# A change to a kernel

A Trainium2 kernel in Tile for eight cores. Each change is traced through the code before it is run; then its result is given, and at the end why.

## The inputs

From the reference program:

~~~python
kernel_name = 'mk_macaron_d2_jaxref_r8_be6ae6'
~~~

The reference program's inputs, by name, type and shape, before any split over the cores:

~~~text
L0_attn_x: bfloat16 [16, 512, 128]
L0_attn_WQ: bfloat16 [128, 128]
L0_attn_WK: bfloat16 [128, 128]
L0_attn_WV: bfloat16 [128, 128]
L0_ffn_Wg: bfloat16 [128, 8]
L0_ffn_bg: bfloat16 [8]
L0_ffn_W1: bfloat16 [8, 128, 512]
L0_ffn_b1: bfloat16 [8, 512]
L0_ffn_W2: bfloat16 [8, 512, 128]
L0_ffn_b2: bfloat16 [8, 128]
L1_attn_W_in: bfloat16 [512, 128]
L1_attn_conv_w1: bfloat16 [256, 4]
L1_attn_conv_b1: bfloat16 [256]
L1_attn_conv_w2: bfloat16 [256, 4]
L1_attn_conv_b2: bfloat16 [256]
L1_attn_conv_gates: bfloat16 [2]
L1_attn_W_x: bfloat16 [96, 256]
L1_attn_W_dt: bfloat16 [256, 64]
L1_attn_b_dt: bfloat16 [256]
L1_attn_A_log: bfloat16 [256, 16]
L1_attn_D_param: bfloat16 [256]
L1_attn_W_out: bfloat16 [128, 256]
L1_ffn_gate_w: bfloat16 [128, 8]
L1_ffn_w1: bfloat16 [8, 128, 512]
L1_ffn_b1: bfloat16 [8, 512]
L1_ffn_w2: bfloat16 [8, 512, 128]
L1_ffn_b2: bfloat16 [8, 128]
L1_ffn_gamma: bfloat16 [128]
L1_ffn_beta: bfloat16 [128]
~~~

## The kernel

This version passes the check below.

~~~python
import concourse.bass as bass
import concourse.tile as tile
from concourse import mybir
from concourse.masks import make_identity
A = mybir.AluOpType
F = mybir.ActivationFunctionType
AX = mybir.AxisListType
BF = mybir.dt.bfloat16
FH = mybir.dt.float16
F32 = mybir.dt.float32
I32 = mybir.dt.int32
U32 = mybir.dt.uint32
CAP = 2458.0
EPS = 1e-5
NEG = -1.0e30
ALL = [list(range(8))]
def input_shard_spec():
    return {"L0_attn_x": (("core_a", "core_b", "hbm"), None, None)}
def kernel(tc, ins, outs):
    from contextlib import ExitStack
    nc = tc.nc
    V, S, G, PE, SP = nc.vector, nc.scalar, nc.gpsimd, nc.tensor, nc.sync
    out = outs[0]
    es = ExitStack()
    with es:
        cst = es.enter_context(tc.sbuf_pool(name="cst", bufs=1))
        wk = es.enter_context(tc.sbuf_pool(name="wk", bufs=2))
        w1p = es.enter_context(tc.sbuf_pool(name="w1p", bufs=1))
        htp = es.enter_context(tc.sbuf_pool(name="htp", bufs=6))
        f2p = es.enter_context(tc.sbuf_pool(name="f2p", bufs=5))
        hp = es.enter_context(tc.sbuf_pool(name="hp", bufs=3))
        hcp = es.enter_context(tc.sbuf_pool(name="hcp", bufs=2))
        dap = es.enter_context(tc.sbuf_pool(name="dap", bufs=8))
        ygp = es.enter_context(tc.sbuf_pool(name="ygp", bufs=2))
        mm = es.enter_context(tc.psum_pool(name="mm", bufs=2))
        yp = es.enter_context(tc.psum_pool(name="yp", bufs=2))
        ap_ = es.enter_context(tc.psum_pool(name="ac", bufs=2))
        mp = es.enter_context(tc.psum_pool(name="mp", bufs=2))
        dram = es.enter_context(tc.tile_pool(name="dr", bufs=1, space=bass.MemoryType.DRAM))
        pid = V.partition_id()
        xin = ins["L0_attn_x"]
        xb = [w1p.tile([128, 4, 128], BF, name=f"xk0{h}") for h in range(2)]
        for h in range(2):
            SP.dma_start(out=xb[h][:], in_=xin[h, :, :].rearrange("(p j) d -> p j d", j=4))
        def load(name, shape, ap, dt=BF):
            t = cst.tile(shape, dt, name=name)
            SP.dma_start(out=t[:], in_=ap)
            return t
        Wg0b = load("Wg0b", [128, 8], ins["L0_ffn_Wg"][:, :])
        bg0b = load("bg0b", [128, 8], ins["L0_ffn_bg"][:].partition_broadcast(128))
        W1 = [None, None]
        W2 = [None, None]
        b1b = [None, None]
        b2r = [None, None]
        def load_moe(i, pre, w1, b1, w2, b2):
            W1[i] = cst.tile([128, 8, 512], BF, name=f"W1_{i}")
            W2[i] = cst.tile([128, 8, 4, 128], BF, name=f"W2_{i}")
            b1b[i] = load(f"b1b{i}", [128, 8, 4], ins[b1][:, :].rearrange("e (p c) -> p e c", c=4))
            b2r[i] = cst.tile([32, 4, 128], BF, name=f"b2r{i}")
            G.memset(b2r[i][:], 0.0)
            for q in range(4):
                SP.dma_start(out=W1[i][:, 2 * q : 2 * q + 2, :], in_=ins[w1][2 * q : 2 * q + 2, :, :].rearrange("e d f -> d e f"))
                SP.dma_start(out=W2[i][:, 2 * q : 2 * q + 2, :, :], in_=ins[w2][2 * q : 2 * q + 2, :, :].rearrange("e (p c) d -> p e c d", c=4))
            for j in range(4):
                SP.dma_start(out=b2r[i][8 * j : 8 * j + 8, j, :], in_=ins[b2][:, :])
        load_moe(0, "L0", "L0_ffn_W1", "L0_ffn_b1", "L0_ffn_W2", "L0_ffn_b2")
        WQ = load("WQ", [128, 128], ins["L0_attn_WQ"][:, :])
        WK = load("WK", [128, 128], ins["L0_attn_WK"][:, :])
        WV = load("WV", [128, 128], ins["L0_attn_WV"][:, :])
        Wg1b = load("Wg1b", [128, 8], ins["L1_ffn_gate_w"][:, :])
        gab = load("gab", [128, 1], ins["L1_ffn_gamma"][:].rearrange("(p o) -> p o", o=1))
        beb = load("beb", [128, 1], ins["L1_ffn_beta"][:].rearrange("(p o) -> p o", o=1))
        load_moe(1, "L1", "L1_ffn_w1", "L1_ffn_b1", "L1_ffn_w2", "L1_ffn_b2")
        Win = load("Win", [128, 4, 128], ins["L1_attn_W_in"][:, :].rearrange("(c p) d -> p c d", p=128))
        cw = [load(f"cw{k}", [128, 2, 4], ins[f"L1_attn_conv_w{k+1}"][:, :].rearrange("(c p) j -> p c j", p=128)) for k in range(2)]
        cb = [load(f"cb{k}", [128, 2], ins[f"L1_attn_conv_b{k+1}"][:].rearrange("(c p) -> p c", p=128)) for k in range(2)]
        cgt = load("cgt", [128, 2], ins["L1_attn_conv_gates"][:].partition_broadcast(128))
        Wx = load("Wx", [96, 256], ins["L1_attn_W_x"][:, :])
        Wdt = load("Wdt", [128, 2, 64], ins["L1_attn_W_dt"][:, :].rearrange("(c p) r -> p c r", p=128))
        bdt = load("bdt", [128, 2], ins["L1_attn_b_dt"][:].rearrange("(c p) -> p c", p=128))
        Alg = load("Alg", [128, 2, 16], ins["L1_attn_A_log"][:, :].rearrange("(c p) n -> p c n", p=128))
        Dp = load("Dp", [128, 2], ins["L1_attn_D_param"][:].rearrange("(c p) -> p c", p=128))
        Wout = load("Wout", [128, 256], ins["L1_attn_W_out"][:, :])
        idf = cst.tile([128, 128], F32, name="idf")
        make_identity(nc, idf[:])
        idb = cst.tile([128, 128], BF, name="idb")
        idh = cst.tile([128, 128], FH, name="idh")
        G.tensor_copy(out=idb[:], in_=idf[:])
        G.tensor_copy(out=idh[:], in_=idf[:])
        onesb = cst.tile([128, 128], BF, name="onesb")
        G.memset(onesb[:], 1.0)
        U = cst.tile([128, 128], BF, name="U")
        G.affine_select(out=U[:], in_=onesb[:], pattern=[[1, 128]], compare_op=A.is_gt, fill=0.0, base=0, channel_multiplier=-1)
        cmask = cst.tile([128, 128], BF, name="cmask")
        G.memset(cmask[:], 0.0)
        G.affine_select(out=cmask[:], in_=cmask[:], pattern=[[-1, 128]], compare_op=A.is_ge, fill=NEG, base=0, channel_multiplier=1)
        iota8 = cst.tile([128, 8], F32, name="iota8")
        G.iota(iota8[:], pattern=[[1, 8]], base=0, channel_multiplier=0, allow_small_or_imprecise_dtypes=True)
        rtab = cst.tile([128, 16], F32, name="rtab")
        G.memset(rtab[:, 0:8], 1.0)
        G.memset(rtab[:, 8:16], 0.0)
        rlt = cst.tile([128, 8], F32, name="rlt")
        V.tensor_copy(out=rlt[:], in_=rtab[:, bass.ds(8 - pid, 8)])
        def tof(src, shape, name):
            t = cst.tile(shape, F32, name=name)
            G.tensor_copy(out=t[:], in_=src[:])
            return t
        Wg = [tof(Wg0b, [128, 8], "Wg0"), tof(Wg1b, [128, 8], "Wg1")]
        bg0 = tof(bg0b, [128, 8], "bg0")
        b1 = [tof(b1b[i], [128, 8, 4], f"b1_{i}") for i in range(2)]
        gaf = tof(gab, [128, 1], "gaf")
        bef = tof(beb, [128, 1], "bef")
        x = [cst.tile([128, 4, 128], F32, name=f"x{h}") for h in range(2)]
        for h in range(2):
            G.tensor_copy(out=x[h][:], in_=xb[h][:])
        def rsqrt(v, n):
            y = wk.tile([128, n], F32, name="rs_y")
            t = wk.tile([128, n], F32, name="rs_t")
            V.tensor_scalar(out=y[:].bitcast(I32), in0=v[:].bitcast(I32), scalar1=1, scalar2=None, op0=A.arith_shift_right)
            V.tensor_scalar(out=y[:].bitcast(I32), in0=y[:].bitcast(I32), scalar1=-1.0, scalar2=float(0x5F3759DF), op0=A.mult, op1=A.add)
            for _ in range(2):
                V.scalar_tensor_tensor(out=t[:], in0=y[:], scalar=-0.5, in1=y[:], op0=A.mult, op1=A.mult)
                V.tensor_tensor(out=t[:], in0=t[:], in1=v[:], op=A.mult)
                V.scalar_tensor_tensor(out=y[:], in0=t[:], scalar=1.5, in1=y[:], op0=A.add, op1=A.mult)
            return y
        epsq = cst.tile([128, 2], F32, name="epsq")
        G.memset(epsq[:, 0:1], EPS)
        G.memset(epsq[:, 1:2], EPS * EPS)
        def ln(h, dt, double=False, act=False, src=None):
            src = x[h] if src is None else src
            st = wk.tile([128, 4, 6], F32, name="ln_st")
            mv = wk.tile([128, 4, 2], F32, name="ln_mv")
            for j in range(4):
                V.bn_stats(out=st[:, j, :], in_=src[:, j, :])
            for j in range(4):
                V.bn_aggr(out=mv[:, j, :], in_=st[:, j, :])
            yield
            n = 8 if double else 4
            if act:
                r = wk.tile([128, n], F32, name="ln_ra")
                lv = wk.tile([128, n], F32, name="ln_lv")
                if double:
                    S.activation(lv[:, 0:4], mv[:, :, 1], F.Ln, scale=1.0 + EPS, bias=epsq[:, 1:2])
                S.activation(lv[:, n - 4 : n], mv[:, :, 1], F.Ln, bias=epsq[:, 0:1])
                S.activation(r[:], lv[:], F.Exp, scale=-0.5)
            else:
                ve = wk.tile([128, n], F32, name=f"ln_ve{n}")
                if double:
                    V.tensor_scalar(out=ve[:, 0:4], in0=mv[:, :, 1], scalar1=1.0 + EPS, scalar2=EPS * EPS, op0=A.mult, op1=A.add)
                V.tensor_scalar(out=ve[:, n - 4 : n], in0=mv[:, :, 1], scalar1=EPS, scalar2=None, op0=A.add)
                r = rsqrt(ve, n)
            yield
            xn = f2p.tile([128, 4, 128], F32, name="f2k") if dt == F32 else wk.tile([128, 4, 128], dt, name="xnh")
            for j in range(4):
                V.tensor_scalar(out=xn[:, j, :], in0=src[:, j, :], scalar1=mv[:, j, 0:1], scalar2=r[:, j : j + 1], op0=A.subtract, op1=A.mult)
            if double:
                ca = wk.tile([128, 4], F32, name="ln_ca")
                cbv = wk.tile([128, 4], F32, name="ln_cb")
                V.tensor_scalar(out=ca[:], in0=r[:, 4:8], scalar1=0.5, scalar2=1.0, op0=A.mult, op1=A.add)
                V.scalar_tensor_tensor(out=cbv[:], in0=r[:, 4:8], scalar=-0.5, in1=mv[:, :, 0], op0=A.mult, op1=A.mult)
                self_res = (ca, cbv)
            else:
                self_res = None
            yield
            return xn, self_res
        def residual(h, res, eng):
            ca, cbv = res
            for j in range(4):
                eng.tensor_scalar(out=x[h][:, j, :], in0=x[h][:, j, :], scalar1=ca[:, j : j + 1], scalar2=cbv[:, j : j + 1], op0=A.mult, op1=A.add)
        def route(h, xf, i):
            ps = mp.tile([128, 4, 8], F32, name="mps")
            for j in range(4):
                PE.matmul(ps[:, j, :], lhsT=xf[:, j * 128 : (j + 1) * 128], rhs=Wg[i][:], start=True, stop=True)
            yield
            lg = wk.tile([128, 4, 8], F32, name="lg")
            if i == 0:
                V.tensor_tensor(out=lg[:], in0=ps[:], in1=bg0[:].unsqueeze(1).to_broadcast([128, 4, 8]), op=A.add)
            else:
                V.tensor_copy(out=lg[:], in_=ps[:])
            mx = wk.tile([128, 4, 8], F32, name="mx")
            mi = wk.tile([128, 4, 8], U32, name="mi")
            for j in range(4):
                V.max(out=mx[:, j, :], in_=lg[:, j, :])
                V.max_index(out=mi[:, j, :], in_max=mx[:, j, :], in_values=lg[:, j, :])
            yield
            idx = wk.tile([128, 4, 2], F32, name="idx")
            V.tensor_copy(out=idx[:], in_=mi[:, :, 0:2])
            oh = wk.tile([128, 4, 2, 8], BF, name=f"oh{h}")
            for k in range(2):
                V.tensor_tensor(out=oh[:, :, k, :], in0=iota8[:].unsqueeze(1).to_broadcast([128, 4, 8]), in1=idx[:, :, k : k + 1].to_broadcast([128, 4, 8]), op=A.is_equal)
            df = wk.tile([128, 4], F32, name=f"df{h}")
            V.tensor_tensor(out=df[:], in0=mx[:, :, 0], in1=mx[:, :, 1], op=A.subtract)
            yield
            return oh, df
        def halfgates(df):
            th = wk.tile([128, 4], F32, name="th")
            S.activation(th[:], df[:], F.Tanh, scale=0.5)
            g = wk.tile([128, 4, 2], F32, name="g")
            V.tensor_scalar(out=g[:, :, 0], in0=th[:], scalar1=0.25, scalar2=0.25, op0=A.mult, op1=A.add)
            V.tensor_scalar(out=g[:, :, 1], in0=th[:], scalar1=-0.25, scalar2=0.25, op0=A.mult, op1=A.add)
            return g
        def gates(oh, g, h):
            w = wk.tile([128, 4, 8], F32, name=f"w{h}")
            t = wk.tile([128, 4, 8], F32, name="wt")
            V.tensor_tensor(out=w[:], in0=oh[:, :, 0, :], in1=g[:, :, 0:1].to_broadcast([128, 4, 8]), op=A.mult)
            V.tensor_tensor(out=t[:], in0=oh[:, :, 1, :], in1=g[:, :, 1:2].to_broadcast([128, 4, 8]), op=A.mult)
            V.tensor_tensor(out=w[:], in0=w[:], in1=t[:], op=A.add)
            return w
        def gatesT(w, h):
            ps = mp.tile([32, 128], F32, name="mps")
            PE.transpose(ps[:], w[:].rearrange("p j e -> p (j e)"), idf[:])
            wT = wk.tile([32, 128], FH, name=f"wT{h}")
            V.tensor_copy(out=wT[:], in_=ps[:])
            return wT
        def capacity(ohs):
            cps = mp.tile([128, 16], F32, name="mps")
            n = 0
            for h in range(2):
                for j in range(4):
                    PE.matmul(cps[:], lhsT=onesb[:], rhs=ohs[h][:, j, :, :], start=(n == 0), stop=(n == 7))
                    n += 1
            mine = wk.tile([128, 16], F32, name="cmine")
            V.tensor_copy(out=mine[:], in_=cps[:])
            every = wk.tile([128, 8, 16], F32, name="cevery")
            with tc.collective(replica_groups=ALL, shared_outs=[every[:]], sems=1) as cc:
                (recv,) = cc.sems
                inc = cc.remote_dma_broadcast_einops(every[:], mine[:], remote_sem=recv, repeat="R p f -> S p R f")
                cc.wait_inc(recv, 16, acquire=[every[:]])
            pos = []
            for h in range(2):
                pps = mp.tile([128, 4, 16], F32, name="mps")
                seq = []
                for jj in range(4):
                    seq.append((pps[:], U, ohs[h][:, jj, :, :].rearrange("p k e -> p (k e)").unsqueeze(1).to_broadcast([128, 4, 16])))
                if h == 1:
                    for jj in range(4):
                        seq.append((pps[:], onesb, ohs[0][:, jj, :, :].rearrange("p k e -> p (k e)").unsqueeze(1).to_broadcast([128, 4, 16])))
                for jj in range(3):
                    seq.append((pps[:, jj + 1 :, :], idb, ohs[h][:, jj, :, :].rearrange("p k e -> p (k e)").unsqueeze(1).to_broadcast([128, 3 - jj, 16])))
                for q, (o, l, r) in enumerate(seq):
                    PE.matmul(o, lhsT=l[:], rhs=r, start=(q == 0), stop=(q == len(seq) - 1), skip_group_check=True)
                ph = wk.tile([128, 4, 16], F32, name=f"pos{h}")
                V.tensor_copy(out=ph[:], in_=pps[:])
                pos.append(ph)
            em = wk.tile([128, 8, 16], F32, name="em")
            V.tensor_tensor(out=em[:], in0=every[:], in1=rlt[:].unsqueeze(2).to_broadcast([128, 8, 16]), op=A.mult)
            base = wk.tile([128, 16], F32, name="base")
            V.reduce_sum(out=base[:], in_=em[:].rearrange("p r k -> p k r"), axis=AX.X)
            tot = wk.tile([128, 8], F32, name="tot")
            V.reduce_sum(out=tot[:], in_=every[:, :, 0:8].rearrange("p r k -> p k r"), axis=AX.X)
            V.tensor_tensor(out=base[:, 8:16], in0=base[:, 8:16], in1=tot[:], op=A.add)
            thr = wk.tile([128, 16], F32, name="thr")
            V.tensor_scalar(out=thr[:], in0=base[:], scalar1=-1.0, scalar2=CAP, op0=A.mult, op1=A.add)
            res = []
            for h in range(2):
                kp = wk.tile([128, 4, 16], F32, name="kp")
                V.tensor_tensor(out=kp[:], in0=pos[h][:], in1=thr[:].unsqueeze(1).to_broadcast([128, 4, 16]), op=A.is_lt)
                o2 = wk.tile([128, 4, 2, 8], F32, name=f"ohk{h}")
                V.tensor_tensor(out=o2[:].rearrange("p j k e -> p j (k e)"), in0=kp[:], in1=ohs[h][:].rearrange("p j k e -> p j (k e)"), op=A.mult)
                res.append(o2)
            return res
        class Moe:
            def __init__(self, i, h, pool=True, wide=0, yact=False):
                self.yact = yact
                self.i, self.h, self.pool, self.wide = i, h, pool, wide
                self.out = None
                self.hT = {}
                self.acc = None
                self.pend, self.ypend = [], []
                self.w = None
                self.done1 = self.done2 = 0
            def prep(self, act=False, lnact=False, src=None):
                h, i = self.h, self.i
                self.xT = wk.tile([128, 512], FH, name=f"xT{h}")
                xn, res = yield from ln(h, F32, double=(i == 1), act=lnact, src=src)
                ps = mp.tile([128, 512], F32, name="mps")
                for j in range(4):
                    PE.transpose(ps[:, j * 128 : (j + 1) * 128], xn[:, j, :], idf[:])
                yield
                self.xf = xf = f2p.tile([128, 512], F32, name="f2k")
                if act:
                    if i == 1:
                        S.activation(self.xT[:], ps[:], F.Identity, scale=gaf[:, 0:1], bias=bef[:, 0:1])
                    else:
                        S.copy(self.xT[:], ps[:])
                if i == 1:
                    V.tensor_scalar(out=xf[:], in0=ps[:], scalar1=gaf[:, 0:1], scalar2=bef[:, 0:1], op0=A.mult, op1=A.add)
                else:
                    V.tensor_copy(out=xf[:], in_=ps[:])
                if not act:
                    V.tensor_copy(out=self.xT[:], in_=xf[:])
                if res is not None:
                    residual(h, res, V if not act else G)
                yield
            def route(self):
                self.oh, self.df = yield from route(self.h, self.xf, self.i)
            def th(self):
                self.g = halfgates(self.df)
            def gate(self, oh=None):
                self.w = gates(self.oh if oh is None else oh, self.g, self.h)
            def mm1(self, e, c0, c1):
                i = self.i
                if c0 == 0:
                    if self.wide == 2:
                        t = w1p.tile([128, 4, 512], FH, name=f"{'BC'[e // 4]}b{e % 4}")
                        self.hT[e] = [t[:, 0:2, :], t[:, 2:4, :]]
                    elif self.wide == 1 and e >= 6:
                        self.hT[e] = [dap.tile([128, 2, 512], FH, name="dA")[:] for _ in range(2)]
                    else:
                        t = htp.tile([128, 4, 512], FH, name="hT")
                        self.hT[e] = [t[:, 0:2, :], t[:, 2:4, :]]
                hT = self.hT[e]
                for c in range(c0, c1):
                    ps = mm.tile([128, 512], F32, name="mm1")
                    PE.matmul(ps[:], lhsT=W1[i][:, e, c::4], rhs=self.xT[:], start=True, stop=True)
                    S.activation(hT[c // 2][:, c % 2, :], ps[:], F.Gelu if i == 1 else F.Gelu_apprx_tanh, bias=b1[i][:, e, c : c + 1])
            def mm2(self, e, j0, j1):
                i, h = self.i, self.h
                hT = self.hT[e]
                if j0 == 0:
                    if self.w is None and len(self.ypend) >= 2:
                        self.y = ap_.tile([128, 4, 128], F32, name="acc")
                    else:
                        self.y = yp.tile([128, 4, 128], F32, name="y")
                y = self.y
                for j in range(j0, j1):
                    for c in range(4):
                        PE.matmul(y[:, j, :], lhsT=hT[c // 2][:, c % 2, j * 128 : (j + 1) * 128], rhs=W2[i][:, e, c, :], start=(c == 0), stop=(c == 3))
                if j1 == 4:
                    del self.hT[e]
                    self.ypend.append((e, y))
            def gate_y(self):
                while self.ypend and self.w is not None:
                    e, y = self.ypend.pop(0)
                    yg = ygp.tile([128, 4, 128], FH, name="yg")
                    V.tensor_tensor(out=yg[:], in0=y[:], in1=self.w[:, :, e : e + 1].to_broadcast([128, 4, 128]), op=A.mult)
                    self.pend.append((e, yg))
                    if e == (5 if self.pool else 2):
                        self.wT = gatesT(self.w, self.h)
                    if self.ypend:
                        self.flush()
            def flush(self):
                while self.pend:
                    e, yg = self.pend.pop(0)
                    first = 6 if self.pool else 0
                    if e < first:
                        self.last = G.tensor_tensor(out=x[self.h][:], in0=x[self.h][:], in1=yg[:], op=A.add)
                        continue
                    if e == first:
                        self.acc = ap_.tile([128, 4, 128], F32, name="acc")
                    PE.matmul(self.acc[:], lhsT=idh[:], rhs=yg[:], start=(e == first), stop=(e == 7), skip_group_check=True)
                    if e == 6:
                        PE.matmul(self.acc[:], lhsT=self.wT[:], rhs=b2r[self.i][:], start=False, stop=False, skip_group_check=True)
            def finish(self):
                self.gate_y()
                self.flush()
                if self.out is None:
                    V.tensor_tensor(out=x[self.h][:], in0=x[self.h][:], in1=self.acc[:], op=A.add)
                else:
                    for u in range(2):
                        V.tensor_tensor(out=self.out[u][:].rearrange("p (j d) -> p j d", j=2), in0=x[self.h][:, 2 * u : 2 * u + 2, :], in1=self.acc[:, 2 * u : 2 * u + 2, :], op=A.add)
        fifo = []
        cur = [None]
        def half1(m):
            e, k = m.done1 // 2, m.done1 % 2
            m.mm1(e, 2 * k, 2 * k + 2)
            m.done1 += 1
            fifo.append((m, e, k))
        def pick(m, pri, early):
            cand = fifo if cur[0] is None else [t for t in fifo if t[0] is cur[0]]
            if cur[0] is None and pri is not None:
                cand = [t for t in fifo if t[0] is pri] + [t for t in fifo if t[0] is not pri]
            seen = set()
            for t in cand:
                q, e, k = t
                if id(q) in seen:
                    continue
                seen.add(id(q))
                if (q.w is None and not early) or (q.w is None and k == 0 and len(q.ypend) >= (4 if q.pool else 3)) or q.done1 < 2 * e + 2 or (q is m and q.done1 == 2 * e + 2):
                    if pri is None:
                        return None
                    continue
                fifo.remove(t)
                cur[0] = q if k == 0 else None
                return t
            return None
        def tick(m=None, side=None, n=1, fast=False, lagj=0, pri=None, early=False):
            first, second = [], []
            if m is not None and m.done1 < 16:
                e, k = m.done1 // 2, m.done1 % 2
                first = [(e, 2 * k), (e, 2 * k + 1)]
                m.done1 += 1
            for _ in range(2 if (len(fifo) > 4 or m is None or fast) else 1):
                t = pick(m, pri, early)
                if t is None:
                    break
                second += [(t[0], t[1], 2 * t[2]), (t[0], t[1], 2 * t[2] + 1)]
            if first:
                fifo.append((m, first[0][0], first[0][1] // 2))
            per = (len(second) + 1) // 2 if first else len(second)
            for u in range(2):
                if first:
                    m.mm1(first[u][0], first[u][1], first[u][1] + 1)
                for q, e, j in second[u * per : (u + 1) * per]:
                    q.mm2(e, j, j + 1)
                    if j == lagj:
                        q.gate_y()
                    if j == max(lagj + 1, 3 if m is not None else 1):
                        q.flush()
                    if j == 3 and e == 7:
                        q.finish()
            if side is not None:
                for _ in range(n):
                    next(side, None)
        def drain(m, side=None, n=1):
            while any(q is m for q, _, _ in fifo):
                tick(None, side, n)
        C, vaug, pT = {}, [], []
        def setup_attn():
            mps_ = mp.tile([128, 128], F32, name="mps")
            PE.matmul(mps_[:], lhsT=WQ[:], rhs=WK[:], start=True, stop=True)
            Mqk = C['Mqk'] = cst.tile([128, 128], FH, name="Mqk")
            V.tensor_copy(out=Mqk[:], in_=mps_[:])
            wtp = mp.tile([128, 128], BF, name="mps")
            PE.transpose(wtp[:], WV[:], idb[:])
            WVT = C['WVT'] = cst.tile([128, 128], BF, name="WVT")
            V.tensor_copy(out=WVT[:], in_=wtp[:])
            vaug[:] = [cst.tile([128, 4, 130], FH, name="vaug")] * 2
            pT[:] = [cst.tile([128, 4, 512], FH, name="pT")] * 2
            G.memset(vaug[0][:], 1.0)
            G.memset(pT[0][:], 0.0)
        def xT_nat(h, name, act=False):
            xn, _ = yield from ln(h, FH)
            ps = mp.tile([128, 512], FH, name="mps")
            for j in range(4):
                PE.transpose(ps[:, j * 128 : (j + 1) * 128], xn[:, j, :], idh[:])
            yield
            xT = wk.tile([128, 512], FH, name=name)
            o, i = xT[:].rearrange("d (p j) -> d j p", j=4), ps[:].rearrange("d (j p) -> d j p", j=4)
            if act:
                S.copy(o, i)
            else:
                V.tensor_copy(out=o, in_=i)
            return xT
        def attn_a(h, st):
            xT = yield from xT_nat(h, "xTn")
            qps = mp.tile([128, 512], F32, name="mps")
            PE.matmul(qps[:], lhsT=C["Mqk"][:], rhs=xT[:], start=True, stop=True)
            qT = hp.tile([128, 512], FH, name="hs")
            V.tensor_scalar(out=qT[:], in0=qps[:], scalar1=float(128.0**-0.5), scalar2=None, op0=A.mult)
            yield
            nm = wk.tile([128, 4], F32, name="snm")
            m4 = wk.tile([128, 4], F32, name="sm")
            st["ss"], st["nm"] = [], nm
            for i in range(4):
                n = (i + 1) * 128
                sp_ = mp.tile([128, 512], F32, name="mps")
                PE.matmul(sp_[:, 0:n], lhsT=qT[:, i * 128 : n], rhs=xT[:, 0:n], start=True, stop=False, skip_group_check=True)
                PE.matmul(sp_[:, i * 128 : n], lhsT=idb[:], rhs=cmask[:], start=False, stop=True, skip_group_check=True)
                z = hp.tile([128, 512], BF, name="db")
                V.tensor_scalar(out=z[:, 0:n], in0=sp_[:, 0:n], scalar1=0.0, scalar2=NEG, op0=A.is_equal, op1=A.mult)
                s = f2p.tile([128, 512], F32, name="f2k")
                V.tensor_tensor_reduce(out=s[:, 0:n], in0=sp_[:, 0:n], in1=z[:, 0:n], scale=1.0, scalar=-3.0e38, op0=A.add, op1=A.max, accum_out=m4[:, i : i + 1])
                G.tensor_scalar(out=nm[:, i : i + 1], in0=m4[:, i : i + 1], scalar1=-1.0, scalar2=None, op0=A.mult)
                st["ss"].append(s)
                yield
            vps = mp.tile([128, 4, 128], F32, name="mps")
            for tb in range(4):
                PE.matmul(vps[:, tb, :], lhsT=xT[:, tb * 128 : (tb + 1) * 128], rhs=C["WVT"][:], start=True, stop=True)
            V.tensor_copy(out=vaug[h][:, :, 0:128], in_=vps[:])
            yield
        def attn_b(h, st):
            ps = []
            for i in range(4):
                n = (i + 1) * 128
                p = dap.tile([128, 512], FH, name="dA")
                S.activation(p[:, 0:n], st["ss"][i][:, 0:n], F.Exp, bias=st["nm"][:, i : i + 1])
                ps.append(p)
            yield
            for i in range(4):
                n = (i + 1) * 128
                p = ps[i]
                tp = mp.tile([128, 4, 128], FH, name="mps")
                for tb in range(i + 1):
                    PE.transpose(tp[:, tb, :], p[:, tb * 128 : (tb + 1) * 128], idh[:])
                V.tensor_copy(out=pT[h][:, 0 : i + 1, i * 128 : n], in_=tp[:, 0 : i + 1, :])
                yield
            for jj in range(2):
                ops = mp.tile([128, 2, 130], F32, name="mps")
                for j2 in range(2):
                    j = jj * 2 + j2
                    for tb in range(4):
                        PE.matmul(ops[:, j2, 0:129], lhsT=pT[h][:, tb, j::4], rhs=vaug[h][:, tb, 0:129], start=(tb == 0), stop=(tb == 3))
                ri = wk.tile([128, 2], F32, name="ri")
                V.reciprocal(out=ri[:], in_=ops[:, :, 128])
                for j2 in range(2):
                    j = jj * 2 + j2
                    V.scalar_tensor_tensor(out=x[h][:, j, :], in0=ops[:, j2, 0:128], scalar=ri[:, j2 : j2 + 1], in1=x[h][:, j, :], op0=A.mult, op1=A.add)
                yield
        def setup_mamba():
            r = {}
            cwf = [tof(cw[k], [128, 2, 4], f"cwf{k}") for k in range(2)]
            r["cbf"] = [tof(cb[k], [128, 2], f"cbf{k}") for k in range(2)]
            r["bdtf"] = tof(bdt, [128, 2], "bdtf")
            Dpf = tof(Dp, [128, 2], "Dpf")
            dg = cst.tile([128, 2, 2, 4, 128], BF, name="dg")
            for k in range(2):
                for c in range(2):
                    for j in range(4):
                        G.tensor_scalar(out=dg[:, k, c, j, :], in0=idb[:], scalar1=cwf[k][:, c, j : j + 1], scalar2=None, op0=A.mult)
            dD = cst.tile([128, 2, 128], BF, name="dD")
            for c in range(2):
                G.tensor_scalar(out=dD[:, c, :], in0=idb[:], scalar1=Dpf[:, c : c + 1], scalar2=None, op0=A.mult)
            r["dg"], r["dD"] = dg, dD
            WinT = cst.tile([128, 4, 128], BF, name="WinT")
            tp = mp.tile([128, 4, 128], BF, name="mps")
            for c in range(4):
                PE.transpose(tp[:, c, :], Win[:, c, :], idb[:])
            V.tensor_copy(out=WinT[:], in_=tp[:])
            WxT = cst.tile([128, 2, 96], BF, name="WxT")
            tp = mp.tile([128, 2, 96], BF, name="mps")
            for c in range(2):
                PE.transpose(tp[:, c, :], Wx[:, c * 128 : (c + 1) * 128], idb[0:96, 0:96])
            V.tensor_copy(out=WxT[:], in_=tp[:])
            WdtT = cst.tile([64, 2, 128], BF, name="WdtT")
            tp = mp.tile([64, 2, 128], BF, name="mps")
            for c in range(2):
                PE.transpose(tp[:, c, :], Wdt[:, c, :], idb[:])
            V.tensor_copy(out=WdtT[:], in_=tp[:])
            WoT = cst.tile([128, 2, 128], BF, name="WoT")
            tp = mp.tile([128, 2, 128], BF, name="mps")
            for c in range(2):
                PE.transpose(tp[:, c, :], Wout[:, c * 128 : (c + 1) * 128], idb[:])
            V.tensor_copy(out=WoT[:], in_=tp[:])
            r.update(WinT=WinT, WxT=WxT, WdtT=WdtT, WoT=WoT)
            An = cst.tile([128, 2, 16], F32, name="An")
            S.activation(An[:], Alg[:], F.Exp)
            G.tensor_scalar(out=An[:], in0=An[:], scalar1=-1.0, scalar2=None, op0=A.mult)
            r["An"] = An
            gm = cst.tile([128, 2], F32, name="gm")
            gmx = cst.tile([128, 1], F32, name="gmx")
            V.reduce_max(out=gmx[:], in_=cgt[:], axis=AX.X)
            V.tensor_scalar(out=gm[:], in0=cgt[:], scalar1=gmx[:, 0:1], scalar2=None, op0=A.subtract)
            S.activation(gm[:], gm[:], F.Exp)
            gs = cst.tile([128, 1], F32, name="gs")
            V.reduce_sum(out=gs[:], in_=gm[:], axis=AX.X)
            V.reciprocal(out=gs[:], in_=gs[:])
            V.tensor_scalar(out=gm[:], in0=gm[:], scalar1=gs[:, 0:1], scalar2=None, op0=A.mult)
            r["gm"] = gm
            r["xpad"] = [[cst.tile([128, 518], FH, name=f"xpad{h}{c}") for c in range(2)] for h in range(2)]
            for h in range(2):
                for c in range(2):
                    G.memset(r["xpad"][h][c][:, 0:6], 0.0)
            return r
        bcd = [dram.tile([32, 512], FH, name=f"bcd{h}") for h in range(2)]
        def evac(act, o, i):
            if act:
                S.copy(o, i)
            else:
                V.tensor_copy(out=o, in_=i)
        def mamba_1(h, r, m, act=False):
            m["xT"] = yield from xT_nat(h, "xTn", act)
            yield
            for c in range(2):
                ps = mp.tile([128, 512], F32, name="mps")
                PE.matmul(ps[:], lhsT=r["WinT"][:, c, :], rhs=m["xT"][:], start=True, stop=True)
                evac(act, r["xpad"][h][c][:, 6:518], ps[:])
                yield
        def mamba_2(h, r, m):
            m["xc"], m["zs"], m["xk"] = [], [], []
            for c in range(2):
                xk = []
                for k in range(2):
                    ps = mp.tile([128, 512], F32, name="mps")
                    for j in range(4):
                        o = 6 - (3 - j) * (k + 1)
                        PE.matmul(ps[:], lhsT=r["dg"][:, k, c, j, :], rhs=r["xpad"][h][c][:, o : o + 512], start=(j == 0), stop=(j == 3))
                    t = w1p.tile([128, 512], FH, name=f"xk{k}{c}")
                    S.activation(t[:], ps[:], F.Silu, bias=r["cbf"][k][:, c : c + 1])
                    xk.append(t)
                m["xk"].append(xk)
            for c in range(2):
                ps = mp.tile([128, 512], F32, name="mps")
                PE.matmul(ps[:], lhsT=r["WinT"][:, 2 + c, :], rhs=m["xT"][:], start=True, stop=True)
                z = wk.tile([128, 512], FH, name=f"zs{c}")
                S.activation(z[:], ps[:], F.Silu)
                m["zs"].append(z)
        def mamba_3(h, r, m, act=False):
            for c in range(2):
                xk = m["xk"][c]
                xcc = wk.tile([128, 512], FH, name=f"xc{c}")
                V.tensor_scalar(out=xcc[:], in0=xk[0][:], scalar1=r["gm"][:, 0:1], scalar2=None, op0=A.mult)
                V.scalar_tensor_tensor(out=xcc[:], in0=xk[1][:], scalar=r["gm"][:, 1:2], in1=xcc[:], op0=A.mult, op1=A.add)
                m["xc"].append(xcc)
                yield
            ps = mp.tile([96, 512], F32, name="mps")
            for c in range(2):
                PE.matmul(ps[:], lhsT=r["WxT"][:, c, :], rhs=m["xc"][c][:], start=(c == 0), stop=(c == 1))
            bc = w1p.tile([96, 512], FH, name="bc")
            evac(act, bc[64:96, :], ps[64:96, :])
            SP.dma_start(out=bcd[h][:], in_=bc[64:96, :])
            evac(act, bc[0:64, :], ps[0:64, :])
            m["dtl"] = bc[0:64, :]
            yield
            m["Bb"] = [w1p.tile([128, 4, 512], FH, name=f"Bb{q}") for q in range(4)]
            m["Cb"] = [w1p.tile([128, 4, 512], FH, name=f"Cb{q}") for q in range(4)]
            for q in range(4):
                SP.dma_start(out=m["Bb"][q][:], in_=bcd[h][4 * q : 4 * q + 4, :].partition_broadcast(128))
                SP.dma_start(out=m["Cb"][q][:], in_=bcd[h][16 + 4 * q : 20 + 4 * q, :].partition_broadcast(128))
            yield
        def mamba_4(h, r, m):
            m["dls"], m["dxs"], m["yz"] = [], [], []
            for c in range(2):
                ps = mp.tile([128, 512], F32, name="mps")
                PE.matmul(ps[:], lhsT=r["WdtT"][:, c, :], rhs=m["dtl"], start=True, stop=True)
                dl = wk.tile([128, 512], F32, name=f"dl{c}")
                S.activation(dl[:], ps[:], F.Softplus, bias=r["bdtf"][:, c : c + 1])
                dx = wk.tile([128, 512], BF, name=f"dx{c}")
                G.tensor_tensor(out=dx[:], in0=dl[:], in1=m["xc"][c][:], op=A.mult)
                m["dls"].append(dl)
                m["dxs"].append(dx)
        def scan_a(r, m, q):
            c, n = q // 8, (q % 8) * 2
            dA = dap.tile([128, 2, 512], BF, name="dA")
            for q2 in range(2):
                S.activation(dA[:, q2, :], m["dls"][c][:], F.Exp, scale=r["An"][:, c, n + q2 : n + q2 + 1])
            m.setdefault("dA", {})[q] = dA
        late = []
        def scan_late():
            while late:
                late.pop(0)()
        def scan_b(r, m, q, direct=False):
            c, n = q // 8, (q % 8) * 2
            if n == 0:
                m[f"yps{c}"] = ap_.tile([128, 512], F32, name="acc")
                PE.matmul(m[f"yps{c}"][:], lhsT=r["dD"][:, c, :], rhs=m["xc"][c][:], start=True, stop=False)
            yps = m[f"yps{c}"]
            dA = m["dA"].pop(q)
            db = hp.tile([128, 2, 512], BF, name="db")
            if direct:
                for q2 in range(2):
                    ps = mm.tile([128, 512], F32, name="mm1")
                    for c2 in range(2):
                        PE.matmul(ps[:], lhsT=r["WxT"][:, c2, 64 + n + q2 : 65 + n + q2].to_broadcast([128, 128]), rhs=m["xc"][c2][:], start=(c2 == 0), stop=(c2 == 1))
                    V.tensor_tensor(out=db[:, q2, :], in0=ps[:], in1=m["dxs"][c][:], op=A.mult)
            else:
                G.tensor_tensor(out=db[:], in0=m["dxs"][c][:].unsqueeze(1).to_broadcast([128, 2, 512]), in1=m["Bb"][n // 4][:, n % 4 : n % 4 + 2, :], op=A.mult)
            hs = hp.tile([128, 2, 512], BF, name="hs")
            for q2 in range(2):
                V.tensor_tensor_scan(out=hs[:, q2, :], data0=dA[:, q2, :], data1=db[:, q2, :], initial=0.0, op0=A.mult, op1=A.add)
                if q2 == 0:
                    scan_late()
            def cmul():
                hc = hcp.tile([128, 2, 512], BF, name="hc")
                (G if q % 3 == 1 else V).tensor_tensor(out=hc[:], in0=hs[:], in1=m["Cb"][n // 4][:, n % 4 : n % 4 + 2, :], op=A.mult)
                for q2 in range(2):
                    PE.matmul(yps[:], lhsT=idb[:], rhs=hc[:, q2, :], start=False, stop=(n + q2 == 15))
            late.append(cmul)
        def scan_end(m, c):
            t = w1p.tile([128, 512], BF, name=f"yz{c}")
            V.tensor_tensor(out=t[:], in0=m[f"yps{c}"][:], in1=m["zs"][c][:], op=A.mult)
            m["yz"].append(t)
        def mamba_b(h, r, m):
            ops = mp.tile([128, 4, 128], F32, name="mps")
            for j in range(4):
                for c in range(2):
                    PE.matmul(ops[:, j, :], lhsT=m["yz"][c][:, j::4], rhs=r["WoT"][:, c, :], start=(c == 0), stop=(c == 1))
            V.tensor_tensor(out=x[h][:], in0=ops[:], in1=x[h][:], op=A.add)
        def send(m, last):
            h = m.h
            for u in range(2):
                if last:
                    every = w1p.tile([128, 8, 256], BF, name=f"Bb{u}")
                else:
                    every = htp.tile([128, 8, 256], BF, name="hT")
                with tc.collective(replica_groups=ALL, shared_outs=[every[:]], sems=1) as cc:
                    (recv,) = cc.sems
                    cc.remote_dma_broadcast_einops(every[:], m.out[u][:], remote_sem=recv, repeat="R p f -> S p R f")
                    cc.wait_inc(recv, 16, acquire=[every[:]])
                SP.dma_start(
                    out=out[:, :, :].rearrange("(r b) (p j) d -> b p r j d", b=2, j=4)[h, :, :, 2 * u : 2 * u + 2, :].rearrange("p r j d -> p r (j d)"),
                    in_=every[:],
                )
        def run(*gens):
            gens = list(gens)
            while gens:
                for g in list(gens):
                    if next(g, gens) is gens:
                        gens.remove(g)
        def chain(*gens):
            for g in gens:
                yield from g
        def attention(h, st):
            yield from attn_a(h, st)
        warm = cst.tile([128, 1], F32, name="warm")
        V.memset(warm[:], 0.0)
        ACT, PEE, DVE = mybir.EngineType.Activation, mybir.EngineType.PE, mybir.EngineType.DVE
        A0, A1 = Moe(0, 0), Moe(0, 1)
        B0, B1 = Moe(0, 0, wide=2), Moe(0, 1, wide=1)
        C0, C1 = Moe(1, 0), Moe(1, 1, pool=False)
        D0, D1 = Moe(1, 0, pool=False), Moe(1, 1)
        for m in (D0, D1):
            m.out = [wk.tile([128, 256], BF, name=f"omine{u}") for u in range(2)]
        with tc.manual_schedule(engines={ACT}):
            with tc.manual_schedule(engines={PEE}):
                S.activation(warm[:], warm[:], F.Gelu_apprx_tanh)
                run(A0.prep(act=True, src=xb[0]), A1.prep(act=True, src=xb[1]))
                p = chain(A0.route(), A1.route())
                for _ in range(3):
                    tick(A0, p, 3)
                run(p)
                A0.th()
                A1.th()
                ohk = capacity([A0.oh, A1.oh])
                for _ in range(2):
                    tick(A0, early=True)
                for _ in range(2):
                    tick(A0, early=True, fast=True)
                A0.gate(ohk[0])
                A1.gate(ohk[1])
                A0.gate_y()
                A0.flush()
                while A0.done1 < 16:
                    tick(A0, fast=True)
                while any(q is A0 for q, _, _ in fifo):
                    tick(None)
                    tick(A1, fast=True)
            if True:
                setup_attn()
                st = {}
                p = attn_a(0, st)
                for _ in range(9):
                    tick(A1, p, 1)
                run(p)
                p = chain(attn_b(0, st), B0.prep(act=True))
                next(p)
                while A1.done1 < 16:
                    tick(A1, p, 2, fast=True)
                run(p)
                drain(A1)
                st1 = {}
                p = chain(attn_a(1, st1), B0.route())
                for _ in range(11):
                    tick(B0, p, 1)
                run(p)
                with tc.issue_after(A1.last.ins if hasattr(A1.last, 'ins') else A1.last):
                    r = setup_mamba()
                p = attn_b(1, st1)
                next(p)
                while B0.done1 < 16:
                    tick(B0, p, 2)
                run(p)
            with tc.manual_schedule(engines={PEE}):
                run(chain(B1.prep(act=True), B1.route()))
                half1(B1)
                B0.th()
                B1.th()
                ohk = capacity([B0.oh, B1.oh])
                for _ in range(2):
                    half1(B1)
                    tick(None, early=True, pri=B0)
                    tick(None, early=True, pri=B0)
                half1(B1)
                B0.gate(ohk[0])
                B1.gate(ohk[1])
                B0.gate_y()
                B0.flush()
                n = 0
                while any(q is B0 for q, _, _ in fifo):
                    tick(B1 if n % 2 == 0 else None, pri=B0)
                    n += 1
                p = chain(C0.prep(act=True), C0.route())
                while B1.done1 < 16:
                    tick(B1, p, 1)
                for _ in range(6):
                    next(p, None)
                for _ in range(4):
                    tick(C0, p, 2, fast=True)
                run(p)
                C0.th()
                C0.gate()
                while any(q is B1 for q, _, _ in fifo):
                    tick(C0, fast=True)
                p = chain(C1.prep(), C1.route())
                while C0.done1 < 16:
                    tick(C0, p, 1)
                run(p)
                C1.th()
                C1.gate()
                while any(q is C0 for q, _, _ in fifo):
                    tick(C1, pri=C0)
            if True:
                m0, m1 = {}, {}
                p = mamba_1(0, r, m0)
                while C1.done1 < 16:
                    tick(C1, p, 1)
                run(p)
                mamba_2(0, r, m0)
                drain(C1)
                run(mamba_3(0, r, m0))
                mamba_4(0, r, m0)
                ne = [0]
                def exps(upto):
                    while ne[0] <= min(upto, 31):
                        scan_a(r, (m0, m1)[ne[0] // 16], ne[0] % 16)
                        ne[0] += 1
                def step(g, **kw):
                    scan_b(r, (m0, m1)[g // 16], g % 16, **kw)
                run(mamba_1(1, r, m1))
                exps(3)
                mamba_2(1, r, m1)
            with tc.manual_schedule(engines={DVE}):
                exps(6)
                step(0, direct=True)
                exps(7)
                step(1, direct=True)
                exps(8)
                step(2)
                p = mamba_3(1, r, m1, True)
                next(p)
                exps(9)
                step(3)
                next(p)
                step(4)
                run(p)
                exps(11)
                step(5)
                step(6)
                mamba_4(1, r, m1)
                for g in range(7, 17):
                    exps(g + 7)
                    step(g)
                    if g == 8:
                        scan_end(m0, 0)
                scan_end(m0, 1)
                exps(24)
                step(17)
                mamba_b(0, r, m0)
                exps(25)
                p = chain(D0.prep(act=True), D0.route())
                next(p), next(p), next(p), next(p)
                step(18)
                next(p), next(p)
                exps(26)
                step(19)
                next(p)
                tick(D0)
                tick(D0)
                step(20)
                run(p)
                tick(D0)
                D0.th()
                tick(D0)
                tick(D0)
                step(21)
                D0.gate()
                for g in range(22, 26):
                    tick(D0, lagj=2)
                    tick(D0, lagj=2)
                    tick(D0, lagj=2) if D0.done1 < 16 else None
                    step(g)
                    if g == 24:
                        scan_end(m1, 0)
                while D0.done1 < 16:
                    tick(D0, lagj=2)
                exps(31)
                g = 26
                while any(q is D0 for q, _, _ in fifo):
                    if g < 31:
                        step(g)
                        g += 1
                    tick(None, lagj=2)
                while g < 32:
                    step(g)
                    g += 1
                send(D0, False)
                scan_late()
                scan_end(m1, 1)
                mamba_b(1, r, m1)
                run(D1.prep(act=True))
                p = D1.route()
                for _ in range(4):
                    tick(D1, p, 1)
                run(p)
                D1.th()
                D1.gate()
                while D1.done1 < 16:
                    tick(D1, fast=True)
                drain(D1)
                send(D1, True)
~~~

## The check

Each version is built for the chip and then run in the instruction-level simulator with its race detector on. The run must end, and the outputs must be finite and agree with the reference within bounds. A version can fail by a data race, a semaphore race, a deadlock, NaN or inf, wrong values, a read of memory that it has not written, or a refusal by the build. The simulator fills memory that was never written with NaN and refuses most reads of bytes that still belong to an earlier tile. Tile gives a tile its slot at its first write; tiles of one tag take their slots in the order in which the code first writes them, while other ready work may be reordered; a deadlock over slots is found when the kernel is built.

## Change 1, to the kernel above

~~~diff
--- before.py
+++ after.py
@@ -697,7 +697,7 @@
         ACT, PEE, DVE = mybir.EngineType.Activation, mybir.EngineType.PE, mybir.EngineType.DVE
         A0, A1 = Moe(0, 0), Moe(0, 1)
         B0, B1 = Moe(0, 0, wide=2), Moe(0, 1, wide=1)
-        C0, C1 = Moe(1, 0), Moe(1, 1, pool=False)
+        C0, C1 = Moe(1, 0, pool=False, wide=2), Moe(1, 1, pool=False)
         D0, D1 = Moe(1, 0, pool=False), Moe(1, 1)
         for m in (D0, D1):
             m.out = [wk.tile([128, 256], BF, name=f"omine{u}") for u in range(2)]
@@ -770,34 +770,31 @@
                     tick(B1 if n % 2 == 0 else None, pri=B0)
                     n += 1
                 p = chain(C0.prep(act=True), C0.route())
-                while B1.done1 < 16:
+                for _ in range(4):
                     tick(B1, p, 1)
-                for _ in range(6):
-                    next(p, None)
-                for _ in range(4):
-                    tick(C0, p, 2, fast=True)
+                for _ in range(2):
+                    tick(C0, p, 1, fast=True, pri=C0)
                 run(p)
                 C0.th()
                 C0.gate()
-                while any(q is B1 for q, _, _ in fifo):
-                    tick(C0, fast=True)
-                p = chain(C1.prep(), C1.route())
                 while C0.done1 < 16:
-                    tick(C0, p, 1)
-                run(p)
-                C1.th()
-                C1.gate()
+                    tick(C0, fast=True, pri=C0)
                 while any(q is C0 for q, _, _ in fifo):
-                    tick(C1, pri=C0)
-            if True:
+                    tick(None, pri=C0)
                 m0, m1 = {}, {}
                 p = mamba_1(0, r, m0)
-                while C1.done1 < 16:
-                    tick(C1, p, 1)
-                run(p)
+                while B1.done1 < 16:
+                    tick(B1, p, 1, fast=True)
+                while any(q is B1 for q, _, _ in fifo):
+                    tick(None, p, 1)
+            if True:
+                run(p)
+                q = chain(C1.prep(act=True), C1.route())
+                next(q)
                 mamba_2(0, r, m0)
-                drain(C1)
+                next(q), next(q), next(q), next(q)
                 run(mamba_3(0, r, m0))
+                run(q)
                 mamba_4(0, r, m0)
                 ne = [0]
                 def exps(upto):
@@ -806,32 +803,44 @@
                         ne[0] += 1
                 def step(g, **kw):
                     scan_b(r, (m0, m1)[g // 16], g % 16, **kw)
-                run(mamba_1(1, r, m1))
-                exps(3)
-                mamba_2(1, r, m1)
+                exps(7)
+                C1.th()
             with tc.manual_schedule(engines={DVE}):
-                exps(6)
                 step(0, direct=True)
-                exps(7)
                 step(1, direct=True)
-                exps(8)
-                step(2)
-                p = mamba_3(1, r, m1, True)
-                next(p)
-                exps(9)
-                step(3)
-                next(p)
-                step(4)
-                run(p)
-                exps(11)
-                step(5)
-                step(6)
-                mamba_4(1, r, m1)
-                for g in range(7, 17):
-                    exps(g + 7)
+                C1.gate()
+                for g in range(2, 8):
+                    for _ in range(3):
+                        if C1.done1 < 16:
+                            tick(C1, lagj=2)
+                    step(g)
+                exps(13)
+                g = 8
+                while any(q is C1 for q, _, _ in fifo):
+                    tick(None, lagj=2)
+                    tick(None, lagj=2)
                     step(g)
                     if g == 8:
                         scan_end(m0, 0)
+                    g += 1
+                p = mamba_1(1, r, m1, True)
+                next(p), next(p), next(p)
+                step(g)
+                g += 1
+                run(p)
+                mamba_2(1, r, m1)
+                exps(15)
+                p = mamba_3(1, r, m1, True)
+                step(g)
+                g += 1
+                run(p)
+                mamba_4(1, r, m1)
+                while g < 16:
+                    exps(g + 7)
+                    step(g)
+                    g += 1
+                exps(g + 7)
+                step(16)
                 scan_end(m0, 1)
                 exps(24)
                 step(17)
~~~

### Trace

1. The hunks in order.
- Constructor: C0 changes from `Moe(1, 0)` to `pool=False, wide=2`. Its hidden tiles move from tag `hT` (htp, 6 slots) to the w1p tags `Bb0..3` and `Cb0..3` (1 slot each). Its sum moves from GpSimd adds into x[0] to a PSUM `acc` tile from e=0.
- Middle block: the ten B1 ticks with `p` become four; the six `next(p, None)` are removed; two C0 ticks with n=1 replace four with n=2. C0 is then completed before the rest of B1. Touched: `xT0`, `f2k`, `mps`, `mm1`, `y`, `acc`.
- mamba_1(0) moves under the B1 remainder, and C1.prep/route moves between mamba_2(0) and mamba_4(0). Touched: `xT1`, `xTn`, `xk`, `bc`, `Bb`, `Cb`.
- Scan start: `exps(7)` and `C1.th()` come first; C1's ticks are interleaved with scan steps 2 to 7. Touched: `dA` (8 slots), `hT`, `acc`.
- Scan middle: C1 drains beside steps 8 onward; mamba_1, 2, 3 and 4 of half 1 follow it, with a counter g up to 16.

2. Constructor, wide tiles. In `mm1`, wide 2 gives `t = w1p.tile([128, 4, 512], FH, name=f"{'BC'[e // 4]}b{e % 4}")`, so C0 e=0 takes `Bb0` and e=7 takes `Cb3`. B0 used the same tags. Does a B0 reader outlive C0's first write? The loop `while any(q is B0 for q, _, _ in fifo)` has issued every B0 second matmul before any C0 tick. Later, mamba_3(0) writes `Bb` after `while any(q is C0 ...)` has emptied. Tags are reused in code order, so this closes.

3. Constructor, pool=False. In `flush`, `first` is 0, so the acc tile opens at e=0 with `start=(e == first)` and stops at e=7. The bias matmul at e=6 needs `self.wT`, set when `e == (5 if self.pool else 2)`, hence at e=2. The bias is present and `finish` adds acc into x[0]. This closes.

4. Middle block: the state on entry. B1.done1 is 1+2+1 = 4 after the `half1` calls. B0 has 16 halves in fifo; four `tick(None, early=True, pri=B0)` take two each, which is 8 halves (e 0 to 3). The drain of the remaining 8 takes four ticks at two each, since `len(fifo) > 4`; n=0 and n=2 pass B1. B1.done1 is 6 and fifo holds six B1 halves. B0's `finish` has run, so x[0] is ready for C0.prep.

5. Middle block: which stage of `p` has run when C0 first ticks? `p = chain(C0.prep(act=True), C0.route())` is fresh, with no `next` before the loop. The yields of `prep` are as follows.
- `ln` yields after bn_aggr (1), after the rsqrt (2) and after the normalisation into xn (3).
- `prep` then transposes xn into `ps` and yields (4).
- The code after that yield holds `S.activation(self.xT[:], ps[:], F.Identity, ...)`, the xf write and the residual, and then yields (5).
- `route` has yields 6, 7 and 8.

6. The new loop is `for _ in range(4): tick(B1, p, 1)`. Each tick ends with `for _ in range(n): next(side, None)`, n=1, so after four ticks `p` stands at yield 4. The transposes have been issued. The copy of `ps` into `self.xT` has not.

7. The next call is `tick(C0, p, 1, fast=True, pri=C0)`. C0.done1 is 0, so `first` is [(0,0),(0,1)]. The body runs `m.mm1(first[u][0], first[u][1], first[u][1] + 1)` for u=0 and u=1, and only after that loop comes `next(side, None)`. Does `mm1` use something already written? It issues `PE.matmul(ps[:], lhsT=W1[i][:, e, c::4], rhs=self.xT[:], ...)`. `self.xT` exists as a Python object, because `self.xT = wk.tile([128, 512], FH, name=f"xT{h}")` ran at the first `next`. So no attribute error arises; the matmul names a tile that has no write before it in the code.

8. Could another writer cover those bytes? For C0 (h=0, i=1, act=True) the only write to this `xT0` tile is the `S.activation` after yield 4; the `V.tensor_copy` form belongs to `not act`. A0 and B0 wrote other tiles of the same tag. Since wk has two slots, a physical slot could still hold A0's activations, but those are another tile's data. `p` is advanced past the write by the `next` at the end of this same tick, so the two matmuls of e=0, c=0 and c=1 precede it.

9. Could scheduling repair the order? Tile derives its dependencies from the traced sequence: this read comes before the write, so the edge between them would be the write waiting for the read, not the reverse. In addition, this region sits in `tc.manual_schedule(engines={PEE})`, which keeps PE as written. The passing form had ten B1 ticks and six further `next` calls, 16 advances against 8 yields, so xT was complete before the first C0 tick. The D0 path makes seven `next` calls before `tick(D0)`. The removed advances carried the ordering. At least one more advance was needed; four of the required five occur.

10. The second C0 tick (c=2, 3) follows yield 5, so it reads a written xT. `run(p)` finishes the route before `C0.th()`, so df exists. Only hidden chunks 0 and 1 of expert 0 are affected.

11. Middle block, picks. B1 at four ticks reaches done1=10 with e 0 to 2 consumed and four halves left. The C0 ticks pick B1 e3 (fast, two halves), as C0's own halves are skipped by `q.w is None and not early`. B1's acc opens at e=6, after C0's acc has been finished. No PSUM shortage arises there.

12. Tail of the block. `mamba_1(0)` needs x[0] with C0 finished: the C0 drain precedes it. C1.prep needs x[1] with B1 finished: the B1 drain precedes it. B1's last experts hold four `dA` tiles, which are read before `exps(7)` asks for eight. These close.

13. Scan start. Steps 0 to 7 pop dA 0 to 7, and `exps(13)` adds six: within eight. Six groups of three ticks guarded by `C1.done1 < 16` complete C1's 16 halves.

14. `acc` has two slots: yps0, then C1's acc, then yps1 at step 8. yps0 is released only by `scan_end(m0, 0)` after step 8. Is that a circle? Only DVE is manual there. Step 8's scans need no yps1, and `scan_late` emits step 7's final yps0 matmuls, which PE may take while the first yps1 matmul waits. scan_end can then release yps0. No cycle follows from the printed lines.

15. Scan middle. mamba_3(1) rewrites `Bb` and `Cb` while steps up to 15 of half 0 still read them; with one slot the loads wait for those readers, and half 1 first reads them at step 16. Nothing fails on its own here.

16. Weighing. The `acc` question in step 14 is only possible and closes. The read of `self.xT` at C0's first tick is certain on every schedule, because tracing order alone fixes it. How it surfaces, as a builder refusal of a tile with no slot or as a simulator read of unwritten bytes, is not settled by the printed lines; its nature is a read of memory not yet written. The forecast is a failure of that kind.

Verdict before the run: it reads memory that it has not written, or goes out of bounds (chance of passing: 3 in 100).

### Result

The version read memory that it had not written, or went out of bounds.

~~~text
concourse.bass_interp.WorkerFailure: Worker process crashed during simulation: 1 (exit code 1), 2 (exit code 1), 3 (exit code 1), 4 (exit code 1), 5 (exit code 1), 6 (exit code 1), 7 (exit code 1), 8 (exit code 1)
Worker 1 raised RuntimeError: Attempt to read data for sbuf tensor xT0_1896 (id: 283) accessed memory that's potentially conflicting with
- xT0_276 (line 274, id: 60)
(The other workers' errors are in this exception's `raised`, and on stderr.)
~~~

## Trying a fix

Steps 6 to 9 found it: the unwritten tile is C0's `self.xT`, likely `xT0_1896`; step 8's earlier tile in that slot is likely A0's, `xT0_276`. The fifth advance of `p` must precede the first C0 tick; one `next(p)` there leaves B1's count at 10.

~~~diff
--- before.py
+++ after.py
@@ -773,4 +773,5 @@
                 for _ in range(4):
                     tick(B1, p, 1)
+                next(p)
                 for _ in range(2):
                     tick(C0, p, 1, fast=True, pri=C0)
~~~

The fifth `next` traces the Identity write of `xT` before C0's matmuls. C1 gets five advances and `run(q)`, D0 gets seven, so neither repeats the slip. The risk is a slot circle: B1's expert 4 keeps one of two `y` slots while C0 runs through the other, but DVE is free there to gate each C0 tile. At step 8, C1's `acc` is already finished, and at most eight `dA` tiles are live. A hidden second fault remains possible. Chance of passing: 83 in 100.

The patched version passed the check.

The run bears out the order of write and reads. The patch cures the fault: `next(p)` traces the write of `xT` before C0's first matmuls, so Tile makes them wait for it. It also moves the next stage of `p`, the matmuls of `route`, one C0 tick earlier. It gives up no part of the change, and the code shows no other place to mend. The forecast's counts hold, but no run tested its slot arguments alone, and the patched version was not run on a chip.

## Why change 1 failed

The printed check decides: most reads of a tile are refused before it has been written, this matmul's read of `self.xT` among them, and Tile orders a read after a write only where the write is traced first. Before the change, ten B1 ticks and six `next(p, None)` calls put the write of `self.xT` ahead of C0's first `mm1`. After it, four B1 ticks leave `p` at its fourth yield, and the write needs a fifth advance, which comes only at the end of C0's first tick.

A chip would be harmed (not run). Nothing orders these matmuls after the write, and the Trainium skill's architecture page says engines synchronise only through semaphores. Hidden chunks 0 and 1 of expert 0 would be computed from stale activations, giving wrong values without an error.

The trace in hindsight. The verdict before the run was right. Steps 6 and 7 decided it, and step 8 also foresaw the older tile's bytes in the slot.

Step 11 is false in "The C0 ticks pick B1 e3 (fast, two halves)": the two ticks take four halves, e3 and then e4, which empties B1's entries. Step 14 is false in "Only DVE is manual there": that block is nested in `with tc.manual_schedule(engines={ACT})`. Whether nesting adds the engines is not printed, but neither names PE. Step 1 is loose in "C1.prep/route moves between mamba_2(0) and mamba_4(0)": the first `next(q)` stands before `mamba_2(0, r, m0)`. It is also loose on C0's sum, since experts 6 and 7 already went through `acc` before the change.

The result settles step 16's doubt: the simulator refused the read. The patched version keeps the `acc` order of step 14 and the `Bb`/`Cb` reuse of step 15, so neither fails the check.

To carry over. When a change shortens the run of ticks that advances a generator, count the advances that each tile's write needs, which is one more than the yields before it, and compare them with the advances made before the first reader, remembering that `tick` advances its side generator only after its own matmuls.
